# A change to a kernel

A Trainium2 kernel in Tile for eight cores. Each change is traced through the code before it is run; then its result is given, and at the end why.

## The inputs

From the reference program:

~~~python
kernel_name = 'mk_adaln_d1_jaxref_r8_506a92'
~~~

The reference program's inputs, by name, type and shape, before any split over the cores:

~~~text
L0_attn_x: bfloat16 [4, 512, 128]
L0_attn_wq: bfloat16 [128, 1024]
L0_attn_wk: bfloat16 [128, 256]
L0_attn_wv: bfloat16 [128, 256]
L0_attn_wr: bfloat16 [128, 64]
L0_attn_wo: bfloat16 [1024, 128]
L0_ffn_w_router: bfloat16 [128, 8]
L0_ffn_w_up: bfloat16 [7, 128, 512]
L0_ffn_w_gate: bfloat16 [7, 128, 512]
L0_ffn_w_down: bfloat16 [7, 512, 128]
L0_ffn_ws_up: bfloat16 [128, 512]
L0_ffn_ws_gate: bfloat16 [128, 512]
L0_ffn_ws_down: bfloat16 [512, 128]
L0_c: bfloat16 [4, 128]
L0_wmod: bfloat16 [128, 768]
~~~

## The kernel

This version passes the check below. Parts that the changes do not touch are left out, as marked.

~~~python
import math
from contextlib import ExitStack
import numpy as np
import concourse.bass as bass
from concourse import mybir
from concourse.kernels import custom_comms
DT = mybir.dt
F32, F16, BF16, F32R = DT.float32, DT.float16, DT.bfloat16, DT.float32r
ACT = mybir.ActivationFunctionType
ALU = mybir.AluOpType
AX = mybir.AxisListType
MAGIC = 12582912.0
TWO_PI = 6.283185
BIGM = 16384.0
def input_shard_spec():
    return {
        "L0_attn_x": (("core_a", "core_b"), None, None),
        "L0_attn_wq": (None, "hbm"),
        "L0_attn_wk": (None, "hbm"),
        "L0_attn_wv": (None, "hbm"),
        "L0_attn_wr": (None, "hbm"),
        "L0_attn_wo": ("hbm", None),
        "L0_c": (("core_a", "core_b"), None),
    }
def kernel(tc, ins, outs):
# ... lines 26 to 37 left out
    c32[:, 133] = MAGIC
    c16 = np.zeros((128, 384), np.float16)
    c16[:, 0:128] = np.eye(128)
    c16[:, 128:256] = np.triu(np.ones((128, 128)), 1)
    c16[:, 256:384] = 1.0
    csel = np.zeros((16, 8, 128), np.float32)
    for hl in range(2):
        for t in range(4):
            for s in range(2):
                csel[8 * hl + 4 * s + t, 4 * hl + t, 64 * s : 64 * s + 64] = 1.0
    csel_d = nc.inline_tensor(csel.reshape(16, 1024), name="cseltab")
    c32_d = nc.inline_tensor(c32, name="c32tab")
    c16_d = nc.inline_tensor(c16, name="c16tab")
    with ExitStack() as es:
        cst = es.enter_context(tc.sbuf_pool(name="cst", bufs=1))
        dram = es.enter_context(tc.tile_pool(name="dram", bufs=1, space=bass.MemoryType.DRAM))
        psW = es.enter_context(tc.psum_pool(name="psW", bufs=1))
        at = es.enter_context(ExitStack())
        psS = at.enter_context(tc.psum_pool(name="psS", bufs=3))
        psR = at.enter_context(tc.psum_pool(name="psR", bufs=2))
        psO = at.enter_context(tc.psum_pool(name="psO", bufs=2))
        pid = nc.sync.partition_id()
        g = pid % 2
        vid = nc.vector.partition_id()
        gv = vid % 2
        def ps(pool, tag, shape=(128, 512), dt=F32):
            return pool.tile(list(shape), dt, name=tag, tag=tag)
        xb = cst.tile([128, 4, 128], BF16, name="xb")
        nc.sync.dma_start(out=xb[:], in_=x_in[0].rearrange("(t p) e -> p t e", p=128))
        cc = cst.tile([128, 1], BF16, name="cc")
        nc.scalar.dma_start(out=cc[:], in_=ins["L0_c"][:, :].rearrange("o e -> e o"))
        wmod = cst.tile([128, 768], BF16, name="wmod")
        nc.scalar.dma_start(out=wmod[:], in_=ins["L0_wmod"][:, :])
        k32 = cst.tile([128, 136], F32, name="k32")
        nc.sync.dma_start(out=k32[:], in_=c32_d[:, 0:136])
        wrs = cst.tile([128, 32], BF16, name="wrs")
        nc.sync.dma_start(out=wrs[:], in_=ins["L0_attn_wr"][:, :])
        k16 = cst.tile([128, 384], F16, name="k16")
        nc.sync.dma_start(out=k16[:], in_=c16_d[:, :])
        wqs = cst.tile([128, 512], BF16, name="wqs")
        nc.sync.dma_start(out=wqs[:], in_=ins["L0_attn_wq"][:, :])
        wks = cst.tile([128, 128], BF16, name="wks")
        nc.sync.dma_start(out=wks[:], in_=ins["L0_attn_wk"][:, :])
        wvs = cst.tile([128, 128], BF16, name="wvs")
        nc.sync.dma_start(out=wvs[:], in_=ins["L0_attn_wv"][:, :])
        wos = cst.tile([128, 8, 128], BF16, name="wos")
# ... lines 84 to 86 left out
        xh = cst.tile([128, 2, 128], BF16, name="xh")
        nc.sync.dma_start(
            out=xh[:],
            in_=x_in[0, bass.ds(g * 256, 256), :].rearrange("(t p) e -> p t e", p=128),
        )
        wu = cst.tile([128, 8, 512], BF16, name="wu")
        wg = cst.tile([128, 8, 512], BF16, name="wg")
        wd = cst.tile([128, 8, 4, 128], BF16, name="wd")
        wrt = cst.tile([128, 8], BF16, name="wrt")
        id32 = k32[:, 0:128]
# ... lines 97 to 105 left out
        modc = cst.tile([128, 6], F32, name="modc")
        opc = cst.tile([128, 6], F32, name="opc")
        gab = cst.tile([128, 2, 128], F32, name="gab")
        mrow = cst.tile([128, 2, 128], F32, name="mrow")
        recv = cst.tile([128, 8, 256], F32, name="recv")
        def layernorm(wk1, src, nt, tag):
            st = wk1.tile([128, nt, 6], F32, name=tag + "st")
            mv = wk1.tile([128, nt, 2], F32, name=tag + "mv")
            sd = wk1.tile([128, nt], F32, name=tag + "sd")
            rs = wk1.tile([128, nt], F32, name=tag + "rs")
            nm = wk1.tile([128, nt], F32, name=tag + "nm")
            xn = wk1.tile([128, nt, 128], F32, name=tag + "xn")
# ... lines 118 to 132 left out
        def transpose_mod(wk1, pt, xn, nt, ica, isa, tag, wkh=None):
# ... lines 134 to 136 left out
            h32 = wk1.tile([128, n], F32, name=tag + "h32")
            hh = (wkh or wk1).tile([128, n], F16, name=tag + "hh")
            hl = (wkh or wk1).tile([128, n], F16, name=tag + "hl")
# ... lines 140 to 148 left out
        if True:
# ... lines 150 to 155 left out
            for i in range(2):
                qkt_ = wkA.tile([128, 2, 4, 512], F32R, name=f"qkt{i}")
                nc.gpsimd.memset(qkt_[64:128].bitcast(F32), 0.0)
                qktt.append(qkt_)
            ec = wk1.tile([128, 1], F32, name="ec")
# ... lines 161 to 163 left out
            rc = wk1.tile([128, 1], F32, name="rc")
            nc.vector.reciprocal(out=rc[:], in_=ec[:])
            sc = wk1.tile([128, 1], F32, name="sc")
            nc.vector.tensor_tensor(out=sc[:], in0=rc[:], in1=cc[:], op=ALU.mult)
            sc2 = wkA.tile([128, 2], F16, name="sc2")
            nc.vector.tensor_copy(out=sc2[:, 0:1], in_=sc[:])
            nc.vector.tensor_tensor(out=sc2[:, 1:2], in0=sc[:], in1=sc2[:, 0:1], op=ALU.subtract)
            pm = ps(psR, "pr")
            for j in range(6):
                nc.tensor.matmul(
                    out=pm[:, 2 * j : 2 * j + 2], lhsT=wmod[:, j * 128 : (j + 1) * 128], rhs=sc2[:],
                    start=True, stop=True,
                )
            mod2 = wk1.tile([128, 6, 2], F32, name="mod2")
# ... lines 178 to 180 left out
            _, hh, hl = transpose_mod(wk1, ps(psO, "po"), xn, 4, 1, 0, "a", wkA)
            pl = ps(psR, "pr")
# ... lines 183 to 188 left out
            lg = wk1.tile([128, 4, 8, 4], F32, name="lg")
            nc.vector.tensor_copy(out=lg[:].rearrange("p t h n -> p (t h n)"), in_=pl[:, 0:128])
            m1 = wk1.tile([128, 4, 8], F32, name="m1")
            m2 = wk1.tile([128, 4, 8], F32, name="m2")
            qmt = wk1.tile([128, 4, 8, 2, 5], F16, name="qmt")
# ... lines 194 to 199 left out
            lg2 = wk1.tile([128, 4, 8, 4], F32, name="lg2")
# ... lines 201 to 208 left out
            mem = wk1.tile([128, 4, 8, 4], F16, name="mem")
            nc.vector.tensor_tensor(out=mem[:], in0=qmt[:, :, :, 0, 0:4], in1=qmt[:, :, :, 1, 0:4], op=ALU.add)
            pc = ps(psR, "pr")
# ... lines 212 to 217 left out
            ppt = wk1.tile([128, 4, 8, 2], F16, name="ppt")
            sm = wk1.tile([128, 32, 2, 4], F32, name="sm")
# ... lines 220 to 228 left out
            wkd = wk1.tile([128, 2, 2, 4, 32], BF16, name="wkd")
# ... lines 230 to 233 left out
            wqd = wkA.tile([128, 4, 2, 2, 2, 32], BF16, name="wqd")
            def dup_wq(p):
                for lh in range(2):
                    nc.gpsimd.tensor_copy(
                        out=wqd[:, p, lh],
                        in_=wqs[:].rearrange("p (h l f) -> p h l f", l=2, f=32)[:, 2 * p : 2 * p + 2, lh, :]
                        .unsqueeze(2).to_broadcast([128, 2, 2, 32]),
                    )
            dup_wq(0)
            ppb = wk1.tile([128, 4, 4, 4, 32], F16, name="ppb")
            def spread_pos(p, eng):
                src = ppt[:].rearrange("p t h s -> p t (h s)")[:, :, 4 * p : 4 * p + 4]
                eng(out=ppb[:, p], in_=src.unsqueeze(3).to_broadcast([128, 4, 4, 32]))
            spread_pos(0, nc.vector.tensor_copy)
            for p in range(1, 4):
                spread_pos(p, nc.gpsimd.tensor_copy)
            for p in range(1, 4):
                dup_wq(p)
            pmk = ps(psR, "pr")
            for t in range(4):
                nc.tensor.matmul(
                    out=pmk[0:80, t * 128 : (t + 1) * 128],
                    lhsT=qmt[:, t].rearrange("p h s c -> p (h s c)"), rhs=id16, start=True, stop=True,
                )
            qkm = wk1.tile([80, 2, 512], F32, name="qkm")
# ... lines 259 to 262 left out
            mk_d = dram.tile([80, 2, 512], F32, name="mk_d")
            nc.sync.dma_start(out=mk_d[:], in_=qkm[:])
            kk = wkA.tile([128, 2, 2, 512], F32, name="kk")
            def project_k(kv):
                for lh in range(2):
                    pk = ps(psO, "po")
                    for i, hx in enumerate((hh, hl)):
                        nc.tensor.matmul(
                            out=pk[:], lhsT=wkd[:, kv, lh].rearrange("p r f -> p (r f)"), rhs=hx[:],
                            start=(i == 0), stop=(i == 1),
                        )
                    nc.scalar.copy(out=kk[:, kv, lh, :], in_=pk[:])
            project_k(0)
            cs = wkA.tile([128, 4, 2, 512], F32, name="cs")
            def angles(p):
                pa = ps(psS, "sc")
                for t in range(4):
                    nc.tensor.matmul(
                        out=pa[:, t * 128 : (t + 1) * 128],
                        lhsT=ppb[:, p, t].rearrange("p a f -> p (a f)"), rhs=id16, start=True, stop=True,
                    )
                a1 = wk1.tile([128, 512], F32, name="a1", bufs=2)
                if p == 0:
                    nc.vector.tensor_scalar(
                        out=a1[:], in0=pa[:], scalar1=theta, scalar2=MAGIC, op0=ALU.mult, op1=ALU.add
                    )
                    nc.vector.tensor_scalar(out=a1[:], in0=a1[:], scalar1=MAGIC, scalar2=None, op0=ALU.subtract)
                else:
                    nc.scalar.activation(out=a1[:], in_=pa[:], func=ACT.Identity, scale=theta, bias=magc)
                    nc.gpsimd.tensor_scalar(out=a1[:], in0=a1[:], scalar1=MAGIC, scalar2=None, op0=ALU.subtract)
                w, aw = cs[:, p, 1, :], cs[:, p, 0, :]
                nc.vector.scalar_tensor_tensor(
                    out=w, in0=pa[:], scalar=theta, in1=a1[:], op0=ALU.mult, op1=ALU.subtract
                )
                nc.scalar.activation(out=aw, in_=w, func=ACT.Abs)
                nc.scalar.activation(out=w, in_=w, func=ACT.Sin, scale=TWO_PI)
                nc.scalar.activation(out=aw, in_=aw, func=ACT.Sin, scale=-TWO_PI, bias=halfpi)
            angles(0)
            def rope_proj(p):
                pq = [ps(psR, "pr") for _ in range(2)]
                for lh in range(2):
                    for i, hx in enumerate((hh, hl)):
                        nc.tensor.matmul(
                            out=pq[lh][:], lhsT=wqd[:, p, lh].rearrange("p a b f -> p (a b f)"), rhs=hx[:],
                            start=(i == 0), stop=(i == 1),
                        )
                return pq
            def rope(p, pq):
                kv = p // 2
                C, S = cs[:, p, 0, :], cs[:, p, 1, :]
                stg = rq.tile([128, 2, 2, 512], F32R, name="stg", bufs=1)
                klo, khi = kk[:, kv, 0, :], kk[:, kv, 1, :]
                tk = [rq.tile([128, 512], F32, name=f"tk{i}", bufs=1) for i in range(2)]
                tq = [rq.tile([128, 512], F32, name=f"tq{i}", bufs=1) for i in range(2)]
                nc.gpsimd.tensor_tensor(out=tk[0][:], in0=khi, in1=C, op=ALU.mult)
                nc.gpsimd.tensor_tensor(out=tk[1][:], in0=klo, in1=S, op=ALU.mult)
                nc.gpsimd.tensor_tensor(out=stg[:, 1, 1, :], in0=tk[0][:], in1=tk[1][:], op=ALU.add)
                for dst, a_, b_, c_, d_, op_ in (
                    (stg[:, 0, 0, :], pq[0][:], C, pq[1][:], S, ALU.subtract),
                    (stg[:, 0, 1, :], pq[1][:], C, pq[0][:], S, ALU.add),
                    (stg[:, 1, 0, :], klo, C, khi, S, ALU.subtract),
                ):
                    nc.vector.tensor_tensor(out=tq[0][:], in0=a_, in1=b_, op=ALU.mult)
                    nc.vector.tensor_tensor(out=tq[1][:], in0=c_, in1=d_, op=ALU.mult)
                    nc.vector.tensor_tensor(out=dst, in0=tq[0][:], in1=tq[1][:], op=op_)
                qkt = qktt[p % 2]
                for r in range(4):
                    for lh in range(2):
                        nc.sync.dma_start(
                            out=qkt[32 * lh : 32 * lh + 32, :, r, :].bitcast(F32),
                            in_=stg[32 * r : 32 * r + 32, :, lh, :].bitcast(F32),
                        )
                    if r == 0:
                        nc.sync.dma_start(
                            out=qkt[64:69].bitcast(F32),
                            in_=mk_d[20 * p : 20 * p + 20].rearrange("(r c) a n -> c a r n", c=5),
                        )
            rope(0, rope_proj(0))
# ... lines 341 to 343 left out
            vv = [wkA.tile([128, 4, 2, 128], F32R, name=f"vv{s}") for s in range(2)]
            vone = wk1.tile([128, 8, 64], F32, name="vone")
            nc.gpsimd.memset(vone[:], 0.0)
            nc.gpsimd.memset(vone[:, :, 0:1], 1.0)
            for s in range(2):
                nc.gpsimd.tensor_copy(
                    out=vv[s][:].rearrange("p t k c -> p (t k) c")[:, :, 64 - 64 * s : 128 - 64 * s], in_=vone[:]
                )
            pv = ps(psR, "pr")
            for t in range(4):
                for i, hx in enumerate((hh, hl)):
                    nc.tensor.matmul(
                        out=pv[:, t * 128 : (t + 1) * 128], lhsT=hx[:, t * 128 : (t + 1) * 128], rhs=wvs[:],
                        start=(i == 0), stop=(i == 1),
                    )
# ... lines 359 to 363 left out
            wdif = wkA.tile([128, 4, 8], F32, name="wdif")
            nc.vector.tensor_tensor(out=wdif[:], in0=m2[:], in1=m1[:], op=ALU.subtract)
            late = wkA.tile([128, 1], F32, name="late")
            nc.vector.tensor_scalar(out=late[:], in0=cs[:, 3, 0, 0:1], scalar1=0.0, scalar2=None, op0=ALU.mult)
            pre.close()
            rp = at.enter_context(tc.sbuf_pool(name="rp", bufs=2))
            wor = wkA.tile([128, 8, 128], F32R, name="wor")
            ww = wkA.tile([128, 8, 2, 4], F32, name="ww")
            wsum = wkA.tile([128, 4, 8], F32, name="wsum")
            selr = wkA.tile([16, 8, 128], F32R, name="selr")
            nc.sync.dma_start(out=selr[:].rearrange("p a b -> p (a b)").bitcast(F32), in_=csel_d[:, :])
            QB = [0, 512, 1024, 1536, 2048]
            CHUNKS = (((0, 0),), ((0, 1), (0, 3)), ((1, 0),), ((1, 1), (1, 3)), ((0, 2), (1, 2)))
            base = {}
            for ci, ch in enumerate(CHUNKS):
                o = QB[ci]
                for t_, jb in ch:
                    base[t_, jb] = o
                    o += 512 - 128 * jb
            PVORDER = [(0, 0), (0, 1), (0, 3), (1, 0), (1, 1), (1, 3), (0, 2), (1, 2)]
            pw = ps(psW, "pw")
            Ps, Ys = {}, {}
            BATCH = ((0, 2), (2, 4), (4, 6), (6, 7), (7, 8))
            bof = {h: bi for bi, (h0, h1) in enumerate(BATCH) for h in range(h0, h1)}
            den = [rp.tile([8 * (h1 - h0), 128], F32, name=f"den{bi}", bufs=1) for bi, (h0, h1) in enumerate(BATCH)]
            wrow = [wkA.tile([8 * (h1 - h0), 128], F32, name=f"wr{bi}") for bi, (h0, h1) in enumerate(BATCH)]
            coef = [
                rp.tile([8 * (h1 - h0), 128], F32R, name=f"coef{bi}", bufs=1) for bi, (h0, h1) in enumerate(BATCH)
            ]
            def view(P, o0, step, cnt):
                v = P[:].rearrange("p (a b) -> p a b", b=128)
                i0, k = o0 // 128, step // 128
                return v[:, i0 : i0 + k * (cnt - 1) + 1 : k, :]
            def mask_diag(P, o0, step, cnt):
                blk = view(P, o0, step, cnt)
                nc.gpsimd.affine_select(
                    out=blk, in_=blk, compare_op=ALU.is_ge, fill=0.0, base=0,
                    pattern=[[0, cnt], [1, 128]], channel_multiplier=-1,
                )
            def qk(u, ci):
                p, r = divmod(u, 4)
                s = r % 2
                if ci == 0:
                    Ps[u] = rp.tile([128, 2560], F32R, name="P", bufs=3)
                P = Ps[u]
                qt = qktt[p % 2]
                sp = ps(psS, "sc")
                o = 0
                for t_, jb in CHUNKS[ci]:
                    n = 512 - 128 * jb
                    nc.tensor.matmul(
                        out=sp[:, o : o + n], lhsT=qt[:, 1, r - s + t_, jb * 128 : jb * 128 + 128],
                        rhs=qt[:, 0, r, jb * 128 : 512], start=True, stop=True,
                    )
                    o += n
                nc.scalar.activation(out=P[:, QB[ci] : QB[ci] + 512], in_=sp[:], func=ACT.Exp, scale=0.125)
                if ci == 3:
                    mask_diag(P, 0, 512, 4)
                    mask_diag(P, 896, 1024, 2)
                elif ci == 4:
                    mask_diag(P, 2048, 256, 2)
            pos_ = {}
            def pvm(u, lo, hi):
                p, r = divmod(u, 4)
                s, kv = r % 2, p // 2
                if lo == 0:
                    pos_[u] = ps(psO, "po")
                po, P = pos_[u], Ps[u]
                for i in range(lo, hi):
                    v, jb = PVORDER[i]
                    n = 512 - 128 * jb
                    c0 = base[v, jb]
                    nc.tensor.matmul(
                        out=po[:, jb * 128 : 512], lhsT=vv[s][:, jb, kv, :], rhs=P[:, c0 : c0 + n],
                        start=(i == 0), stop=(i == 7),
                    )
            def evac(u):
                p, r = divmod(u, 4)
                h, s = 2 * p + r // 2, r % 2
                po = pos_.pop(u)
                Ps.pop(u)
                Y = rp.tile([128, 512], F32, name=f"Y{s}", bufs=4)
                Ys[h, s] = Y
                bi = bof[h]
                row = 8 * (h - BATCH[bi][0]) + 4 * s
                if s == 0:
                    nc.scalar.copy(out=Y[0:65], in_=po[0:65])
                else:
                    nc.vector.tensor_copy(out=Y[:], in_=po[:])
                nc.gpsimd.dma_start(
                    out=den[bi][row : row + 4, :],
                    in_=Y[64 - 64 * s : 65 - 64 * s, :].rearrange("o (t c) -> o t c", t=4),
                )
            def batch_coef(bi):
                nc.vector.reciprocal(out=den[bi][:], in_=den[bi][:])
                nc.vector.tensor_tensor(out=coef[bi][:], in0=den[bi][:], in1=wrow[bi][:], op=ALU.mult)
            def post(h):
                bi = bof[h]
                nr = 8 * (BATCH[bi][1] - BATCH[bi][0])
                cb = ps(psR, "pr")
                for t in range(4):
                    nc.tensor.matmul(
                        out=cb[:, t * 128 : (t + 1) * 128], lhsT=selr[0:nr, 4 * (h - BATCH[bi][0]) + t, :],
                        rhs=coef[bi][:], start=True, stop=True,
                    )
                yT = rp.tile([128, 512], F32R, name="yT")
                for s in range(2):
                    sl = slice(64 * s, 64 * s + 64)
                    nc.vector.tensor_tensor(out=yT[sl], in0=Ys[h, s][sl], in1=cb[sl], op=ALU.mult)
                return yT
            def wo_mm(h, yT):
                for t in range(4):
                    nc.tensor.matmul(
                        out=pw[:, t * 128 : (t + 1) * 128], lhsT=yT[:, t * 128 : (t + 1) * 128],
                        rhs=wor[:, h, :], start=(h == 0 and t == 0), stop=(h == 7), skip_group_check=True,
                    )
            nc.gpsimd.tensor_copy(out=wor[:], in_=wos[:])
            nc.scalar.activation(out=wdif[:], in_=wdif[:], func=ACT.Exp, bias=late[:])
            nc.vector.tensor_scalar(out=wsum[:], in0=wdif[:], scalar1=1.0, scalar2=None, op0=ALU.add)
            nc.vector.reciprocal(out=ww[:, :, 0, :], in_=wsum[:].rearrange("p t h -> p h t"))
            nc.vector.tensor_tensor(
                out=ww[:, :, 1, :], in0=wdif[:].rearrange("p t h -> p h t"), in1=ww[:, :, 0, :], op=ALU.mult
            )
            pend = []
            with tc.manual_schedule(
                engines={mybir.EngineType.PE, mybir.EngineType.Activation, mybir.EngineType.SP}
            ):
                for u in range(17):
                    if u % 4 == 0 and u < 12:
                        rope(u // 4 + 1, rope_proj(u // 4 + 1))
                    if u == 1:
                        pwr = ps(psR, "pr")
                        for bi, (h0, h1) in enumerate(BATCH):
                            nc.tensor.matmul(
                                out=pwr[0 : 8 * (h1 - h0), 0:128],
                                lhsT=ww[:, h0:h1].rearrange("p h s t -> p (h s t)"), rhs=id32,
                                start=True, stop=True,
                            )
                            nc.vector.tensor_copy(out=wrow[bi][:], in_=pwr[0 : 8 * (h1 - h0), 0:128])
                            if bi < 4:
                                pwr = ps(psR, "pr")
                    for ci in range(5):
                        if u < 16:
                            qk(u, ci)
                        if u > 0 and ci > 0:
                            pvm(u - 1, 2 * (ci - 1), 2 * ci)
                    if u > 0:
                        evac(u - 1)
                    for bi, (h0, h1) in enumerate(BATCH):
                        if u == 2 * h1 + 2 and u < 16:
                            batch_coef(bi)
                        for h in range(h0, h1):
                            if u == 2 * h1 + 2 + (h - h0) and u < 16:
                                pend.append((h, post(h)))
                    if len(pend) > 1 or (pend and u == 15):
                        h, y = pend.pop(0)
                        wo_mm(h, y)
                    if u == 16:
                        for bi in (2, 3, 4):
                            h0, h1 = BATCH[bi]
                            if 2 * h1 + 2 >= 16:
                                batch_coef(bi)
                            for h in range(h0, h1):
                                if 2 * h1 + 2 + (h - h0) >= 16:
                                    pend.append((h, post(h)))
                                if len(pend) > 1:
                                    wo_mm(*pend.pop(0))
                        while pend:
                            wo_mm(*pend.pop(0))
                    if u == 3:
                        nc.sync.dma_start(out=wrt[:], in_=ins["L0_ffn_w_router"][:, :])
                        nc.sync.dma_start(out=wg[:, 7, :], in_=ins["L0_ffn_ws_gate"][:, :])
                        nc.sync.dma_start(out=wu[:, 7, :], in_=ins["L0_ffn_ws_up"][:, :])
                    if u in (5, 6, 7):
                        e0, e1 = ((0, 2), (2, 5), (5, 7))[u - 5]
                        nc.sync.dma_start(
                            out=wg[:, e0:e1, :], in_=ins["L0_ffn_w_gate"][e0:e1].rearrange("e d h -> d e h")
                        )
                        nc.sync.dma_start(
                            out=wu[:, e0:e1, :], in_=ins["L0_ffn_w_up"][e0:e1].rearrange("e d h -> d e h")
                        )
                    if u in (9, 10, 11, 12):
                        for e in range(2 * (u - 9), 2 * (u - 9) + 2):
                            src = ins["L0_ffn_w_down"][e] if e < 7 else ins["L0_ffn_ws_down"][:, :]
                            nc.sync.dma_start(out=wd[:, e], in_=src.rearrange("(c p) e -> p c e", p=128))
                    if u == 8:
                        pg = ps(psR, "pr")
                        scb = rp.tile([128, 2, 128], F16, name="scb", bufs=1)
                        for i in range(2):
                            nc.vector.tensor_scalar(
                                out=scb[:, i, :], in0=one16, scalar1=sc2[:, i : i + 1], scalar2=None, op0=ALU.mult
                            )
                        for j, col in enumerate((2, 5, 4, 3)):
# ... lines 557 to 561 left out
                        gsg = rp.tile([128, 256], F32, name="gsg", bufs=1)
                        gmx = rp.tile([128, 256], F32, name="gmx", bufs=1)
# ... lines 564 to 574 left out
                        nc.vector.tensor_scalar(
                            out=mrow[:, 0, :], in0=pg[:, 256:384], scalar1=1.0, scalar2=None, op0=ALU.add
                        )
                        nc.vector.tensor_copy(out=mrow[:, 1, :], in_=pg[:, 384:512])
                    if u == 10:
                        part = rq.tile([128, 8, 256], F32, name="part", tag="stg")
                        nc.gpsimd.memset(part[:], 0.0)
            nc.vector.tensor_copy(
                out=part[:, bass.ds((vid // 2) * 2 + (1 - gv), 1), :].rearrange("p o c -> p (o c)"),
                in_=pw[:, bass.ds((1 - gv) * 256, 256)],
            )
            with tc.collective(replica_groups=[list(range(8))], shared_outs=[recv[:]], sems=1) as cx:
                (rsem,) = cx.sems
                inc = cx.remote_dma_broadcast_einops(recv[:], part[:], remote_sem=rsem, rearrange="R p S f -> S p R f")
                cx.wait_inc(rsem, inc, acquire=[recv[:]])
        x1 = cst.tile([128, 2, 128], F32, name="x1")
        nc.vector.tensor_tensor(
            out=x1[:].rearrange("p t e -> p (t e)"), in0=pw[:, bass.ds(gv * 256, 256)],
            in1=recv[:, bass.ds((vid // 2) * 2 + (1 - gv), 1), :].rearrange("p o c -> p (o c)"), op=ALU.add,
        )
        at.close()
        wk1 = es.enter_context(tc.sbuf_pool(name="wk2", bufs=1))
        psF = es.enter_context(tc.psum_pool(name="psF", bufs=7))
        nc.vector.tensor_tensor(
            out=x1[:], in0=x1[:], in1=gab[:, 0:1, :].to_broadcast([128, 2, 128]), op=ALU.mult
# ... lines 600 to 603 left out
        h2b = wk1.tile([128, 256], BF16, name="h2b")
        nc.vector.tensor_copy(out=h2b[:], in_=h2[:])
        ht = wk1.tile([128, 2, 128], F32, name="ht")
        htb = wk1.tile([128, 2, 128], BF16, name="htb")
# ... lines 608 to 613 left out
        idb = wk1.tile([128, 128], BF16, name="idb")
        nc.gpsimd.tensor_copy(out=idb[:], in_=id16)
        pr = ps(psF, "f")
# ... lines 617 to 622 left out
        rl = wk1.tile([128, 2, 8], F32, name="rl")
        nc.vector.tensor_copy(out=rl[:].rearrange("p t e -> p (t e)"), in_=pr[:, 0:16])
        rm = wk1.tile([128, 2], F32, name="rm")
        nc.vector.tensor_reduce(out=rm[:], in_=rl[:], op=ALU.max, axis=AX.X)
        rmb = rm[:].unsqueeze(2).to_broadcast([128, 2, 8])
        sel = wk1.tile([128, 2, 8], BF16, name="sel")
        rd = wk1.tile([128, 2, 8], F32, name="rd")
        nc.vector.tensor_tensor(out=sel[:], in0=rl[:], in1=rmb, op=ALU.is_equal)
        dsel = wk1.tile([128, 2, 7, 128], BF16, name="dsel")
# ... lines 632 to 637 left out
        wgt = wk1.tile([128, 2, 8], F32, name="wgt")
        rsum = wk1.tile([128, 2], F32, name="rsum")
        def gate_up(srcs, tag):
            acts = []
            for c2 in range(2):
# ... lines 643 to 651 left out
                sg = wk1.tile([128, 512], BF16, name=f"sg{tag}{c2}")
                nc.scalar.activation(out=sg[:], in_=pgt[:], func=ACT.Silu)
                pa = wk1.tile([128, 512], BF16, name=f"pa{tag}{c2}")
# ... lines 655 to 657 left out
        with tc.manual_schedule(engines={mybir.EngineType.Activation}):
# ... lines 659 to 666 left out
            hm = wk1.tile([128, 7, 256], BF16, name="hm")
# ... lines 668 to 688 left out
        acc = wk1.tile([128, 2, 128], F32, name="acc")
        ob = wk1.tile([128, 2, 128], BF16, name="ob")
        allo = wk1.tile([128, 2, 8, 128], BF16, name="allo")
# ... lines 692 to 721 left out
~~~

## The check

Each version is built for the chip and then run in the instruction-level simulator with its race detector on. The run must end, and the outputs must be finite and agree with the reference within bounds. A version can fail by a data race, a semaphore race, a deadlock, NaN or inf, wrong values, a read of memory that it has not written, or a refusal by the build. The simulator fills memory that was never written with NaN and refuses most reads of bytes that still belong to an earlier tile. Tile gives a tile its slot at its first write; tiles of one tag take their slots in the order in which the code first writes them, while other ready work may be reordered; a deadlock over slots is found when the kernel is built. The race detector takes semaphore waits and drains, with what follows from them, as order. Queue order serves between TensorE's matmuls and transposes, except in the row-tile case below; on another engine it does not order a compute instruction's write after an earlier compute instruction's read, whatever the distance. It also counts as data races, when nothing orders them, two engines on one PSUM bank and 32-partition quadrant, reads included; two matmuls from different row tiles of one tiling mode into one bank and quadrant; and two Pool instructions in which different Q7 cores both read or both write the same 16 partitions, the cores being counted from each operand's start partition. A wait on an engine's compute instruction covers its earlier compute instructions. Most reads of SBUF or PSUM bytes last written under another tensor's name are refused, padding included.

## Change 1, to the kernel above

~~~diff
--- before.py
+++ after.py
@@ -40,21 +40,15 @@
     c16[:, 0:128] = np.eye(128)
     c16[:, 128:256] = np.triu(np.ones((128, 128)), 1)
     c16[:, 256:384] = 1.0
-    csel = np.zeros((16, 8, 128), np.float32)
-    for hl in range(2):
-        for t in range(4):
-            for s in range(2):
-                csel[8 * hl + 4 * s + t, 4 * hl + t, 64 * s : 64 * s + 64] = 1.0
-    csel_d = nc.inline_tensor(csel.reshape(16, 1024), name="cseltab")
     c32_d = nc.inline_tensor(c32, name="c32tab")
     c16_d = nc.inline_tensor(c16, name="c16tab")
     with ExitStack() as es:
         cst = es.enter_context(tc.sbuf_pool(name="cst", bufs=1))
         dram = es.enter_context(tc.tile_pool(name="dram", bufs=1, space=bass.MemoryType.DRAM))
-        psW = es.enter_context(tc.psum_pool(name="psW", bufs=1))
         at = es.enter_context(ExitStack())
+        psW = at.enter_context(tc.psum_pool(name="psW", bufs=1))
         psS = at.enter_context(tc.psum_pool(name="psS", bufs=3))
-        psR = at.enter_context(tc.psum_pool(name="psR", bufs=2))
+        psR = at.enter_context(tc.psum_pool(name="psR", bufs=1))
         psO = at.enter_context(tc.psum_pool(name="psO", bufs=2))
         pid = nc.sync.partition_id()
         g = pid % 2
@@ -93,6 +87,16 @@
         wg = cst.tile([128, 8, 512], BF16, name="wg")
         wd = cst.tile([128, 8, 4, 128], BF16, name="wd")
         wrt = cst.tile([128, 8], BF16, name="wrt")
+        nc.sync.dma_start(out=wrt[:], in_=ins["L0_ffn_w_router"][:, :])
+        nc.sync.dma_start(out=wg[:, 7, :], in_=ins["L0_ffn_ws_gate"][:, :])
+        nc.sync.dma_start(out=wu[:, 7, :], in_=ins["L0_ffn_ws_up"][:, :])
+        for e0, e1 in ((0, 4), (4, 7)):
+            nc.sync.dma_start(out=wg[:, e0:e1, :], in_=ins["L0_ffn_w_gate"][e0:e1].rearrange("e d h -> d e h"))
+            nc.sync.dma_start(out=wu[:, e0:e1, :], in_=ins["L0_ffn_w_up"][e0:e1].rearrange("e d h -> d e h"))
+        def load_wd():
+            for e in range(8):
+                src = ins["L0_ffn_w_down"][e] if e < 7 else ins["L0_ffn_ws_down"][:, :]
+                nc.sync.dma_start(out=wd[:, e], in_=src.rearrange("(c p) e -> p c e", p=128))
         id32 = k32[:, 0:128]
         theta = k32[:, 128:129]
         kma = k32[:, 129:130]
@@ -168,7 +172,7 @@
             sc2 = wkA.tile([128, 2], F16, name="sc2")
             nc.vector.tensor_copy(out=sc2[:, 0:1], in_=sc[:])
             nc.vector.tensor_tensor(out=sc2[:, 1:2], in0=sc[:], in1=sc2[:, 0:1], op=ALU.subtract)
-            pm = ps(psR, "pr")
+            pm = ps(psO, "po")
             for j in range(6):
                 nc.tensor.matmul(
                     out=pm[:, 2 * j : 2 * j + 2], lhsT=wmod[:, j * 128 : (j + 1) * 128], rhs=sc2[:],
@@ -249,7 +253,7 @@
                 spread_pos(p, nc.gpsimd.tensor_copy)
             for p in range(1, 4):
                 dup_wq(p)
-            pmk = ps(psR, "pr")
+            pmk = ps(psS, "sc")
             for t in range(4):
                 nc.tensor.matmul(
                     out=pmk[0:80, t * 128 : (t + 1) * 128],
@@ -298,46 +302,72 @@
                 nc.scalar.activation(out=w, in_=w, func=ACT.Sin, scale=TWO_PI)
                 nc.scalar.activation(out=aw, in_=aw, func=ACT.Sin, scale=-TWO_PI, bias=halfpi)
             angles(0)
-            def rope_proj(p):
-                pq = [ps(psR, "pr") for _ in range(2)]
+            def rope_tiles():
+                return rq.tile([128, 2, 2, 512], F32R, name="stg", bufs=1)
+            def rope_proj(p, dst, c0, n):
                 for lh in range(2):
                     for i, hx in enumerate((hh, hl)):
                         nc.tensor.matmul(
-                            out=pq[lh][:], lhsT=wqd[:, p, lh].rearrange("p a b f -> p (a b f)"), rhs=hx[:],
-                            start=(i == 0), stop=(i == 1),
+                            out=dst[:, lh, 0:n], lhsT=wqd[:, p, lh].rearrange("p a b f -> p (a b f)"),
+                            rhs=hx[:, c0 : c0 + n], start=(i == 0), stop=(i == 1),
                         )
-                return pq
-            def rope(p, pq):
+            def rope_q(p, stg, pq, c0, n):
+                C, S = cs[:, p, 0, c0 : c0 + n], cs[:, p, 1, c0 : c0 + n]
+                ta = rq.tile([128, 2, n], F32, name=f"ta{n}", bufs=1)
+                tb = rq.tile([128, 2, n], F32, name=f"tb{n}", bufs=1)
+                q = stg[:, 0, :, c0 : c0 + n]
+                for lh in range(2):
+                    nc.vector.tensor_tensor(out=tb[:, lh, :], in0=pq[:, 1 - lh, 0:n], in1=S, op=ALU.mult)
+                if n == 512:
+                    for lh in range(2):
+                        nc.vector.tensor_tensor(out=ta[:, lh, :], in0=pq[:, lh, 0:n], in1=C, op=ALU.mult)
+                else:
+                    nc.vector.tensor_tensor(
+                        out=ta[:], in0=pq[:, :, 0:n], in1=C.unsqueeze(1).to_broadcast([128, 2, n]), op=ALU.mult
+                    )
+                nc.vector.tensor_tensor(out=q[:, 0, :], in0=ta[:, 0, :], in1=tb[:, 0, :], op=ALU.subtract)
+                nc.vector.tensor_tensor(out=q[:, 1, :], in0=ta[:, 1, :], in1=tb[:, 1, :], op=ALU.add)
+            tk = [rq.tile([128, 512], F32, name=f"tk{i}", bufs=1) for i in range(4)]
+            def kparts(p):
                 kv = p // 2
-                C, S = cs[:, p, 0, :], cs[:, p, 1, :]
-                stg = rq.tile([128, 2, 2, 512], F32R, name="stg", bufs=1)
-                klo, khi = kk[:, kv, 0, :], kk[:, kv, 1, :]
-                tk = [rq.tile([128, 512], F32, name=f"tk{i}", bufs=1) for i in range(2)]
-                tq = [rq.tile([128, 512], F32, name=f"tq{i}", bufs=1) for i in range(2)]
-                nc.gpsimd.tensor_tensor(out=tk[0][:], in0=khi, in1=C, op=ALU.mult)
-                nc.gpsimd.tensor_tensor(out=tk[1][:], in0=klo, in1=S, op=ALU.mult)
-                nc.gpsimd.tensor_tensor(out=stg[:, 1, 1, :], in0=tk[0][:], in1=tk[1][:], op=ALU.add)
-                for dst, a_, b_, c_, d_, op_ in (
-                    (stg[:, 0, 0, :], pq[0][:], C, pq[1][:], S, ALU.subtract),
-                    (stg[:, 0, 1, :], pq[1][:], C, pq[0][:], S, ALU.add),
-                    (stg[:, 1, 0, :], klo, C, khi, S, ALU.subtract),
-                ):
-                    nc.vector.tensor_tensor(out=tq[0][:], in0=a_, in1=b_, op=ALU.mult)
-                    nc.vector.tensor_tensor(out=tq[1][:], in0=c_, in1=d_, op=ALU.mult)
-                    nc.vector.tensor_tensor(out=dst, in0=tq[0][:], in1=tq[1][:], op=op_)
+                return kk[:, kv, 0, :], kk[:, kv, 1, :], cs[:, p, 0, :], cs[:, p, 1, :]
+            def rope_k_pool(p, stg, i):
+                klo, khi, C, S = kparts(p)
+                if i == 0:
+                    nc.gpsimd.tensor_tensor(out=tk[0][:], in0=khi, in1=S, op=ALU.mult)
+                elif i == 1:
+                    nc.gpsimd.tensor_tensor(out=tk[1][:], in0=klo, in1=S, op=ALU.mult)
+                elif i == 2:
+                    nc.gpsimd.tensor_tensor(out=tk[2][:], in0=khi, in1=C, op=ALU.mult)
+                else:
+                    nc.gpsimd.tensor_tensor(out=stg[:, 1, 1, :], in0=tk[1][:], in1=tk[2][:], op=ALU.add)
+            def rope_k_dve(p, stg):
+                klo, khi, C, S = kparts(p)
+                nc.vector.tensor_tensor(out=tk[3][:], in0=klo, in1=C, op=ALU.mult)
+                nc.vector.tensor_tensor(out=stg[:, 1, 0, :], in0=tk[3][:], in1=tk[0][:], op=ALU.subtract)
+            def rope_mask(p):
+                nc.sync.dma_start(
+                    out=qktt[p % 2][64:69].bitcast(F32),
+                    in_=mk_d[20 * p : 20 * p + 20].rearrange("(r c) a n -> c a r n", c=5),
+                )
+            def rope_dma(p, stg, rs):
                 qkt = qktt[p % 2]
-                for r in range(4):
+                for r in rs:
                     for lh in range(2):
                         nc.sync.dma_start(
                             out=qkt[32 * lh : 32 * lh + 32, :, r, :].bitcast(F32),
                             in_=stg[32 * r : 32 * r + 32, :, lh, :].bitcast(F32),
                         )
-                    if r == 0:
-                        nc.sync.dma_start(
-                            out=qkt[64:69].bitcast(F32),
-                            in_=mk_d[20 * p : 20 * p + 20].rearrange("(r c) a n -> c a r n", c=5),
-                        )
-            rope(0, rope_proj(0))
+            pq0 = psW.tile([128, 2, 512], F32, name="pw", tag="pw")
+            rope_proj(0, pq0, 0, 512)
+            stg0 = rope_tiles()
+            rope_mask(0)
+            for i in range(4):
+                rope_k_pool(0, stg0, i)
+            rope_q(0, stg0, pq0, 0, 512)
+            rope_k_dve(0, stg0)
+            rope_dma(0, stg0, range(4))
+            load_wd()
             project_k(1)
             for p in range(1, 4):
                 angles(p)
@@ -349,7 +379,7 @@
                 nc.gpsimd.tensor_copy(
                     out=vv[s][:].rearrange("p t k c -> p (t k) c")[:, :, 64 - 64 * s : 128 - 64 * s], in_=vone[:]
                 )
-            pv = ps(psR, "pr")
+            pv = ps(psO, "po")
             for t in range(4):
                 for i, hx in enumerate((hh, hl)):
                     nc.tensor.matmul(
@@ -367,11 +397,9 @@
             nc.vector.tensor_scalar(out=late[:], in0=cs[:, 3, 0, 0:1], scalar1=0.0, scalar2=None, op0=ALU.mult)
             pre.close()
             rp = at.enter_context(tc.sbuf_pool(name="rp", bufs=2))
-            wor = wkA.tile([128, 8, 128], F32R, name="wor")
+            wor = [wkA.tile([128, 8, 130], F32R, name=f"wor{s}") for s in range(2)]
             ww = wkA.tile([128, 8, 2, 4], F32, name="ww")
             wsum = wkA.tile([128, 4, 8], F32, name="wsum")
-            selr = wkA.tile([16, 8, 128], F32R, name="selr")
-            nc.sync.dma_start(out=selr[:].rearrange("p a b -> p (a b)").bitcast(F32), in_=csel_d[:, :])
             QB = [0, 512, 1024, 1536, 2048]
             CHUNKS = (((0, 0),), ((0, 1), (0, 3)), ((1, 0),), ((1, 1), (1, 3)), ((0, 2), (1, 2)))
             base = {}
@@ -381,15 +409,8 @@
                     base[t_, jb] = o
                     o += 512 - 128 * jb
             PVORDER = [(0, 0), (0, 1), (0, 3), (1, 0), (1, 1), (1, 3), (0, 2), (1, 2)]
-            pw = ps(psW, "pw")
             Ps, Ys = {}, {}
-            BATCH = ((0, 2), (2, 4), (4, 6), (6, 7), (7, 8))
-            bof = {h: bi for bi, (h0, h1) in enumerate(BATCH) for h in range(h0, h1)}
-            den = [rp.tile([8 * (h1 - h0), 128], F32, name=f"den{bi}", bufs=1) for bi, (h0, h1) in enumerate(BATCH)]
-            wrow = [wkA.tile([8 * (h1 - h0), 128], F32, name=f"wr{bi}") for bi, (h0, h1) in enumerate(BATCH)]
-            coef = [
-                rp.tile([8 * (h1 - h0), 128], F32R, name=f"coef{bi}", bufs=1) for bi, (h0, h1) in enumerate(BATCH)
-            ]
+            acc = wkA.tile([128, 4, 128], F32, name="acc")
             def view(P, o0, step, cnt):
                 v = P[:].rearrange("p (a b) -> p a b", b=128)
                 i0, k = o0 // 128, step // 128
@@ -442,111 +463,96 @@
                 h, s = 2 * p + r // 2, r % 2
                 po = pos_.pop(u)
                 Ps.pop(u)
-                Y = rp.tile([128, 512], F32, name=f"Y{s}", bufs=4)
-                Ys[h, s] = Y
-                bi = bof[h]
-                row = 8 * (h - BATCH[bi][0]) + 4 * s
+                Y = rp.tile([128, 512], F32R, name=f"Y{s}", bufs=2)
+                Ys[u] = Y
                 if s == 0:
                     nc.scalar.copy(out=Y[0:65], in_=po[0:65])
                 else:
                     nc.vector.tensor_copy(out=Y[:], in_=po[:])
-                nc.gpsimd.dma_start(
-                    out=den[bi][row : row + 4, :],
-                    in_=Y[64 - 64 * s : 65 - 64 * s, :].rearrange("o (t c) -> o t c", t=4),
-                )
-            def batch_coef(bi):
-                nc.vector.reciprocal(out=den[bi][:], in_=den[bi][:])
-                nc.vector.tensor_tensor(out=coef[bi][:], in0=den[bi][:], in1=wrow[bi][:], op=ALU.mult)
-            def post(h):
-                bi = bof[h]
-                nr = 8 * (BATCH[bi][1] - BATCH[bi][0])
-                cb = ps(psR, "pr")
+            pw_ = {}
+            def wo_mm(u, ts):
+                p, r = divmod(u, 4)
+                h, s = 2 * p + r // 2, r % 2
+                if u not in pw_:
+                    pw_[u] = psW.tile([128, 2, 512], F32, name="pw", tag="pw")
+                kd = 65 if s == 0 else 128
+                for t in ts:
+                    nc.tensor.matmul(
+                        out=pw_[u][:, t // 2, (t % 2) * 130 : (t % 2) * 130 + 130],
+                        lhsT=Ys[u][0:kd, t * 128 : (t + 1) * 128], rhs=wor[s][0:kd, h, :], start=True, stop=True,
+                    )
+            def combine(u):
+                p, r = divmod(u, 4)
+                h, s = 2 * p + r // 2, r % 2
+                pw = pw_.pop(u)
+                Ys.pop(u)
+                cf = rp.tile([128, 2, 2], F32, name="cf", bufs=2)
+                den = pw[:, :, 0:260].rearrange("p a (b c) -> p a b c", c=130)[:, :, :, 128]
+                nc.vector.reciprocal(out=cf[:], in_=den)
+                nc.vector.tensor_tensor(
+                    out=cf[:], in0=cf[:], in1=ww[:, h, s, :].rearrange("p (a b) -> p a b", b=2), op=ALU.mult
+                )
                 for t in range(4):
-                    nc.tensor.matmul(
-                        out=cb[:, t * 128 : (t + 1) * 128], lhsT=selr[0:nr, 4 * (h - BATCH[bi][0]) + t, :],
-                        rhs=coef[bi][:], start=True, stop=True,
-                    )
-                yT = rp.tile([128, 512], F32R, name="yT")
-                for s in range(2):
-                    sl = slice(64 * s, 64 * s + 64)
-                    nc.vector.tensor_tensor(out=yT[sl], in0=Ys[h, s][sl], in1=cb[sl], op=ALU.mult)
-                return yT
-            def wo_mm(h, yT):
-                for t in range(4):
-                    nc.tensor.matmul(
-                        out=pw[:, t * 128 : (t + 1) * 128], lhsT=yT[:, t * 128 : (t + 1) * 128],
-                        rhs=wor[:, h, :], start=(h == 0 and t == 0), stop=(h == 7), skip_group_check=True,
-                    )
-            nc.gpsimd.tensor_copy(out=wor[:], in_=wos[:])
+                    src = pw[:, t // 2, (t % 2) * 130 : (t % 2) * 130 + 128]
+                    sc_ = cf[:, t // 2, t % 2 : t % 2 + 1]
+                    if u == 0:
+                        nc.vector.tensor_scalar(out=acc[:, t, :], in0=src, scalar1=sc_, scalar2=None, op0=ALU.mult)
+                    else:
+                        nc.vector.scalar_tensor_tensor(
+                            out=acc[:, t, :], in0=src, scalar=sc_, in1=acc[:, t, :], op0=ALU.mult, op1=ALU.add
+                        )
+            for s in range(2):
+                lo, dr = (64, 64) if s == 0 else (0, 0)
+                nc.vector.memset(wor[s][lo : lo + 64].bitcast(F32), 0.0)
+                nc.vector.memset(wor[s][:, :, 128:130].bitcast(F32), 0.0)
+                nc.vector.memset(wor[s][dr : dr + 1, :, 128:129].bitcast(F32), 1.0)
+                nc.gpsimd.tensor_copy(
+                    out=wor[s][64 * s : 64 * s + 64, :, 0:128], in_=wos[64 * s : 64 * s + 64]
+                )
             nc.scalar.activation(out=wdif[:], in_=wdif[:], func=ACT.Exp, bias=late[:])
             nc.vector.tensor_scalar(out=wsum[:], in0=wdif[:], scalar1=1.0, scalar2=None, op0=ALU.add)
             nc.vector.reciprocal(out=ww[:, :, 0, :], in_=wsum[:].rearrange("p t h -> p h t"))
             nc.vector.tensor_tensor(
                 out=ww[:, :, 1, :], in0=wdif[:].rearrange("p t h -> p h t"), in1=ww[:, :, 0, :], op=ALU.mult
             )
-            pend = []
+            stg = stg0
             with tc.manual_schedule(
-                engines={mybir.EngineType.PE, mybir.EngineType.Activation, mybir.EngineType.SP}
+                engines={
+                    mybir.EngineType.PE, mybir.EngineType.Activation, mybir.EngineType.SP,
+                    mybir.EngineType.DVE, mybir.EngineType.Pool,
+                }
             ):
-                for u in range(17):
-                    if u % 4 == 0 and u < 12:
-                        rope(u // 4 + 1, rope_proj(u // 4 + 1))
-                    if u == 1:
-                        pwr = ps(psR, "pr")
-                        for bi, (h0, h1) in enumerate(BATCH):
-                            nc.tensor.matmul(
-                                out=pwr[0 : 8 * (h1 - h0), 0:128],
-                                lhsT=ww[:, h0:h1].rearrange("p h s t -> p (h s t)"), rhs=id32,
-                                start=True, stop=True,
-                            )
-                            nc.vector.tensor_copy(out=wrow[bi][:], in_=pwr[0 : 8 * (h1 - h0), 0:128])
-                            if bi < 4:
-                                pwr = ps(psR, "pr")
+                rope_k_pool(1, None, 0)
+                for u in range(18):
+                    np_, k = u // 4 + 1, u % 4
+                    live = np_ < 4 and u < 16
+                    if live and k < 2:
+                        pq = psR.tile([128, 2, 256], F32, name="pr", tag="pr")
+                        rope_proj(np_, pq, 256 * k, 256)
+                        if k == 0:
+                            stg = rope_tiles()
+                            rope_mask(np_)
+                        rope_q(np_, stg, pq, 256 * k, 256)
+                    if live and k == 2:
+                        rope_k_dve(np_, stg)
                     for ci in range(5):
                         if u < 16:
                             qk(u, ci)
-                        if u > 0 and ci > 0:
+                        if 0 < u < 17 and ci > 0:
                             pvm(u - 1, 2 * (ci - 1), 2 * ci)
-                    if u > 0:
+                        if u > 1 and ci in (1, 3):
+                            wo_mm(u - 2, (ci - 1, ci))
+                    if u > 1:
+                        combine(u - 2)
+                    if 0 < u < 17:
                         evac(u - 1)
-                    for bi, (h0, h1) in enumerate(BATCH):
-                        if u == 2 * h1 + 2 and u < 16:
-                            batch_coef(bi)
-                        for h in range(h0, h1):
-                            if u == 2 * h1 + 2 + (h - h0) and u < 16:
-                                pend.append((h, post(h)))
-                    if len(pend) > 1 or (pend and u == 15):
-                        h, y = pend.pop(0)
-                        wo_mm(h, y)
-                    if u == 16:
-                        for bi in (2, 3, 4):
-                            h0, h1 = BATCH[bi]
-                            if 2 * h1 + 2 >= 16:
-                                batch_coef(bi)
-                            for h in range(h0, h1):
-                                if 2 * h1 + 2 + (h - h0) >= 16:
-                                    pend.append((h, post(h)))
-                                if len(pend) > 1:
-                                    wo_mm(*pend.pop(0))
-                        while pend:
-                            wo_mm(*pend.pop(0))
-                    if u == 3:
-                        nc.sync.dma_start(out=wrt[:], in_=ins["L0_ffn_w_router"][:, :])
-                        nc.sync.dma_start(out=wg[:, 7, :], in_=ins["L0_ffn_ws_gate"][:, :])
-                        nc.sync.dma_start(out=wu[:, 7, :], in_=ins["L0_ffn_ws_up"][:, :])
-                    if u in (5, 6, 7):
-                        e0, e1 = ((0, 2), (2, 5), (5, 7))[u - 5]
-                        nc.sync.dma_start(
-                            out=wg[:, e0:e1, :], in_=ins["L0_ffn_w_gate"][e0:e1].rearrange("e d h -> d e h")
-                        )
-                        nc.sync.dma_start(
-                            out=wu[:, e0:e1, :], in_=ins["L0_ffn_w_up"][e0:e1].rearrange("e d h -> d e h")
-                        )
-                    if u in (9, 10, 11, 12):
-                        for e in range(2 * (u - 9), 2 * (u - 9) + 2):
-                            src = ins["L0_ffn_w_down"][e] if e < 7 else ins["L0_ffn_ws_down"][:, :]
-                            nc.sync.dma_start(out=wd[:, e], in_=src.rearrange("(c p) e -> p c e", p=128))
-                    if u == 8:
+                    if live and k < 3:
+                        rope_k_pool(np_, stg, k + 1)
+                    if live and k == 2:
+                        rope_dma(np_, stg, range(4))
+                    if k == 3 and np_ < 3:
+                        rope_k_pool(np_ + 1, None, 0)
+                    if u == 6:
                         pg = ps(psR, "pr")
                         scb = rp.tile([128, 2, 128], F16, name="scb", bufs=1)
                         for i in range(2):
@@ -577,11 +583,11 @@
                         )
                         nc.vector.tensor_copy(out=mrow[:, 1, :], in_=pg[:, 384:512])
                     if u == 10:
-                        part = rq.tile([128, 8, 256], F32, name="part", tag="stg")
+                        part = rq.tile([128, 8, 256], F32, name="part", tag="part")
                         nc.gpsimd.memset(part[:], 0.0)
             nc.vector.tensor_copy(
                 out=part[:, bass.ds((vid // 2) * 2 + (1 - gv), 1), :].rearrange("p o c -> p (o c)"),
-                in_=pw[:, bass.ds((1 - gv) * 256, 256)],
+                in_=acc[:, bass.ds((1 - gv) * 2, 2), :].rearrange("p t e -> p (t e)"),
             )
             with tc.collective(replica_groups=[list(range(8))], shared_outs=[recv[:]], sems=1) as cx:
                 (rsem,) = cx.sems
@@ -589,7 +595,7 @@
                 cx.wait_inc(rsem, inc, acquire=[recv[:]])
         x1 = cst.tile([128, 2, 128], F32, name="x1")
         nc.vector.tensor_tensor(
-            out=x1[:].rearrange("p t e -> p (t e)"), in0=pw[:, bass.ds(gv * 256, 256)],
+            out=x1[:].rearrange("p t e -> p (t e)"), in0=acc[:, bass.ds(gv * 2, 2), :].rearrange("p t e -> p (t e)"),
             in1=recv[:, bass.ds((vid // 2) * 2 + (1 - gv), 1), :].rearrange("p o c -> p (o c)"), op=ALU.add,
         )
         at.close()
~~~

### Trace

1. Hunks in order.
- The `csel` table goes; `psW` moves from `es` to `at`; `psR` goes from 2 bufs to 1.
- The FFN weight loads move ahead of attention, with `load_wd` as a helper.
- `pm` moves to `psO`, `pmk` to `psS`, `pv` to `psO`.
- Rope is split: `rope_proj` over column ranges, `rope_q`, `rope_k_pool`, `rope_k_dve`, `rope_mask`, `rope_dma`; four shared `tk` tiles; `pq0` is a two-bank `psW` tile.
- `wor` becomes two [128,8,130] tiles; `selr`, `den`, `wrow`, `coef` and `yT` go; `acc` is new in `wkA`.
- `evac` writes Y as F32R; `wo_mm` and `combine` work per u; DVE and Pool join the manual schedule; the loop runs 18 trips; the gate block moves to u=6; `part` gets its own tag.
- The exchange and `x1` read `acc` instead of `pw`.

2. PSUM banks. `psW` [128,2,512] F32 is 4 KiB, two banks. 2+3+1+2 = 8, exactly full. At `at.close()` all eight come back and `psF` takes 7. `x1`, written before the close, no longer needs `pw`. This fits.

3. SBUF bytes per partition.
- cst, printed tiles: about 44000.
- wkA: qkt 32768, hh/hl 2048, wqd 2048, kk 8192, cs 16384, vv 8192, wor 8320, acc 2048 and small ones: about 80576.
- rq: stg 8192, tk 8192, ta512/tb512 8192, ta256/tb256 4096, part 8192: 36864.
- rp: P 30720, Y 8192, scb/gsg/gmx 2560, cf 64: 41536.
The sum is 202976 against about 212992 usable (208 KiB, the Trainium skill's SBUF page). `part` has no `bufs`, and the line opening `rq` is left out; a default of 2 would give 211168, still under on printed tiles. The pre-phase pool `wk1` holds about 24 KB, less than `rp`, so it sets no higher peak. An exact total cannot be formed; no overflow is shown.

4. Rope arithmetic. `tb[0]=pq[1]*S`, `ta[0]=pq[0]*C`, subtract: the old lower half. `tb[1]=pq[0]*S`, `ta[1]=pq[1]*C`, add: the old upper half. K: `tk[3]-tk[0]` is klo·C − khi·S; `tk[1]+tk[2]` is klo·S + khi·C. Both agree with the removed lines.

5. Is every part of `stg` written before its DMA? For p=1: before the loop Pool writes tk0. At u=0, `rope_q` fills columns 0:256 and Pool writes tk1. At u=1, columns 256:512 and tk2. At u=2, `rope_k_dve` fills `stg[:,1,0]`, then Pool i=3 fills `stg[:,1,1]`, then `rope_dma`. At u=3, `k == 3 and np_ < 3` writes tk0 for p=2, after the DVE read at u=2. At u=7 it does so for p=3; at u=11 np_=3 stops it. From u=12 `live` is false. All four quarters exist before each DMA.

6. Overwrite of `qktt`. `rope_mask(2)` at u=4 writes `qktt[0]`, last read by `qk(3)`, which is emitted earlier, so Tile orders it. `rope_dma(1)` at u=2 precedes `qk(4)`. `rope_mask(3)` at u=8 follows `qk(7)`. The memset zeros of rows 69:128 stay.

7. Slot cycles.
- `pr`, one slot: pl, pc, pq at u=0,1,4,5, pg at u=6, pq at u=8,9. Each one's readers are emitted before the next first write, and DVE keeps that order.
- `stg`, one slot: the DVE write at u=4 waits for `rope_dma(1)`, ahead on SP with nothing waiting on u=4 in front of it.
- `pw`: `wo_mm(u-2)` at trip u needs `combine(u-3)`, at trip u−1.
- `Y{s}` with 2 bufs: written at u+1, read at u+2, the tag written again at u+3.
- P, 3 bufs: `qk(u)` needs `pvm(u-3)`, at trip u−2.
- `po`, 2 bufs: `pvm(u-1)` needs `evac(u-3)`, at trip u−2.
Every wait points backwards in the emitted order; there is no cycle.

8. Moved PSUM tiles. `pm` precedes the transposes in `po`; `pmk` precedes the angle tiles in `sc`; `pv` follows the `pk` tiles. Each is drained by instructions that do not need the later tile. The evacuating lines for some are left out. Nothing printed closes a loop.

9. `wor` and Y contents. For s=0, `vv[0]` has its ones column at 64, so po row 64 is the denominator. `wor[0]`: rows 64:128 zero, row 64 column 128 one, rows 0:64 from `wos`. `kd = 65` reads exactly the rows that `Y[0:65]` received. For s=1 the denominator is row 0; rows 1..63 of Y are zero, `wor[1][0:64]` is zero with a one at row 0 column 128, and rows 64:128 come from `wos`. Columns 128:130 are set for all rows. No unwritten byte is read. The F32 bitcast memset of an F32R operand has the same form as the one on `qkt_`; DVE memset here writes only SBUF.

10. Could the `wor` copy starting at partition 64 meet another Pool instruction on other Q7 cores?

11. `wo_mm` in PSUM. t=0,1 land at bank 0, floats 0 and 130; t=2,3 in bank 1; 260 floats of 512. Each matmul is a whole group with `start=True`; the Trainium skill's PSUM page says this clears bits and not data, so t=0 survives t=1. ci=1 gives (0,1), ci=3 gives (2,3): all four. `rope_proj` runs its lh=0 pair fully before the lh=1 start in the same bank, so no open group is cut. K=65 and K=128 both need the full row height, so there are no differing row tiles.

12. `combine`. `den` picks column 128 of each 130 block, shape [128,2,2], one PSUM input. `ww[:, h, s, :]` is per token partition and t, matching the output partition. `scalar_tensor_tensor` has one PSUM and one SBUF tensor. u=0 initialises `acc`; u=1..15 add; u=17 does `combine(15)`. Y and the denominator are rounded to F32R, a relative error of the kind `yT` already carried.

13. `acc` dynamic reads: `(1-gv)*2` for two t blocks equals the old 256-column offset; `gv*2` likewise. `acc` in `wkA` is read before `at.close()`; the line opening `wkA` is left out, but its tiles serve the whole loop.

14. Removed waits: the `den` DMAs go with their only readers. The early weight loads write single-use `cst` tiles, and `wd` is read only later. The gate block at u=6 uses `sc2` from `wkA`; its middle is left out.

15. Forecast. No fault follows from the printed lines. The riskiest new access is the denominator column through `wor`, closed by `nc.vector.memset(wor[s][dr : dr + 1, :, 128:129].bitcast(F32), 1.0)` together with `kd = 65 if s == 0 else 128`. Residual risk lies in SBUF space and in the order of the newly manual engines. The version is expected to pass.

Verdict before the run: it passes the check (chance of passing: 77 in 100).

### Result

The version passed the check.

## Why change 1 passed

A near version read memory that it had not written, or went out of bounds:

~~~text
concourse.bass_interp.WorkerFailure: Worker process crashed during simulation: 1 (exit code 1), 2 (exit code 1), 3 (exit code 1), 4 (exit code 1), 5 (exit code 1), 6 (exit code 1), 7 (exit code 1), 8 (exit code 1)
Worker 1 raised RuntimeError: Attempt to read data for sbuf tensor stg_442 (id: 77) accessed memory that's potentially conflicting with
- stg_315 (line 306, id: 61)
(The other workers' errors are in this exception's `raised`, and on stderr.)
~~~

From that version to this one:

~~~diff
--- before.py
+++ after.py
@@ -536,5 +536,4 @@
                     if live and k == 2:
                         rope_k_dve(np_, stg)
-                        rope_dma(np_, stg, range(4))
                     for ci in range(5):
                         if u < 16:
@@ -550,4 +549,6 @@
                     if live and k < 3:
                         rope_k_pool(np_, stg, k + 1)
+                    if live and k == 2:
+                        rope_dma(np_, stg, range(4))
                     if k == 3 and np_ < 3:
                         rope_k_pool(np_ + 1, None, 0)
~~~

The easiest break is reading `stg` before its last quarter is written. `rope_tiles` gives `stg` with `bufs=1`, so the tile taken at u=0 reuses the bytes of `stg0`. Its quarters are filled over several trips: `rope_q` at k=0 and k=1, `rope_k_dve` at k=2 for `stg[:, 1, 0, :]`, and lastly `rope_k_pool(np_, stg, k + 1)` at k=2, where i=3 writes `stg[:, 1, 1, :]`. `rope_dma` with lh=1 reads `stg[32 * r : 32 * r + 32, :, lh, :]`, which includes that quarter. In the passing version `rope_dma(np_, stg, range(4))` is issued after the Pool add, so Tile orders the DMA behind the write.

The near version issued the DMA directly after `rope_k_dve`, ahead of the loop of `qk` and of the Pool add. Tile takes dependencies from issue order, so the read came first, and the add became a write after that read. The quarter then still belonged to the earlier tile: the message names `stg_442` in conflict with `stg_315`, very likely the u=0 tile and `stg0`. The two runs differ only in this call's place. The rule that refuses such bytes is the check's, confirmed by the message. Stale K values would be the effect on a chip (not run).

The trace in hindsight. The deciding step is 5: it runs p=1 and ends with "Pool i=3 fills `stg[:,1,1]`, then `rope_dma`", the very order in which the near version differs. The slot recounts of step 7 and the sums of step 3 (202976, or 211168 with a second buffer) hold. Steps 3, 8, 13 and 14 rested partly on left-out lines: the opening of `rq` and `wkA`, some evacuations and the gate block. In step 11, that K=65 and K=128 share one row height was a guess. The pass settles the doubts on space, on slot cycles with DVE and Pool manually ordered, and on row tiles in the check, but not on a chip.

To carry over. When a one-buffer tile is filled in quarters by several engines over several trips, list every quarter the DMA reads and check that the last write is issued before the DMA; Tile cannot order a read behind a write that the code issues later.
